# A change to a kernel

A Trainium2 kernel in raw Bass. Each change is traced through the code before it is run; then its result is given, and at the end why.

## The inputs

From the reference program:

~~~python
kernel_name = 'mk_seq_postln_d1_jaxref_r8_f6368e'
_drawn_inputs = setup_inputs
def setup_inputs(seed: int=0):
    np.random.seed(seed)
    _w = jnp.asarray
    def _L0_attn_setup():
        import jax, jax.numpy as jnp
        import numpy as np
        N_HEAD = 16
        N_EMBD = 128
        key = jax.random.key(seed)
        k1, k2 = jax.random.split(key)
        x = jax.random.normal(k1, (2, 256, N_EMBD), dtype=jnp.float32)
        w_qkv = jax.random.normal(k2, (N_EMBD, 3 * N_EMBD), dtype=jnp.float32) * N_EMBD ** (-0.5)
        return {'x': x, 'w_qkv': w_qkv}
    _L0_attn_in = _L0_attn_setup()
    def _L0_ffn_setup():
        import jax, jax.numpy as jnp
        import numpy as np
        DIM = 128
        HIDDEN = 384
        SCALE = 1.0 / 127.0
        def _dequant(w_int, dtype):
            return w_int.astype(dtype) * jnp.asarray(SCALE, dtype)
        key = jax.random.key(seed)
        k_x, k_g, k_u, k_d = jax.random.split(key, 4)
        x = jax.random.normal(k_x, (4, 256, DIM), dtype=jnp.float32)
        w_gate = jax.random.randint(k_g, (HIDDEN, DIM), -127, 128, dtype=jnp.int32)
        w_up = jax.random.randint(k_u, (HIDDEN, DIM), -127, 128, dtype=jnp.int32)
        w_down = jax.random.randint(k_d, (DIM, HIDDEN), -127, 128, dtype=jnp.int32)
        return {'x': x, 'w_gate': w_gate, 'w_up': w_up, 'w_down': w_down}
    _L0_ffn_in = _L0_ffn_setup()
    _d = {'L0_attn_x': _L0_attn_in['x'], 'L0_attn_w_qkv': _L0_attn_in['w_qkv'], 'L0_ffn_w_gate': _L0_ffn_in['w_gate'], 'L0_ffn_w_up': _L0_ffn_in['w_up'], 'L0_ffn_w_down': _L0_ffn_in['w_down']}
    _x0 = _d['L0_attn_x']
    _d['L0_attn_x'] = jax.random.normal(jax.random.fold_in(jax.random.key(seed), 1), (8, 512, 128), dtype=_x0.dtype)
    del _x0
    return _d
def setup_inputs(seed=0):
    import zlib
    import numpy as np
    out = dict(_drawn_inputs(seed))
    spreads = {}
    factors = {}
    for name, (base, spread) in spreads.items():
        noise = np.random.default_rng([zlib.crc32(name.encode()), seed]).standard_normal(out[name].shape)
        drawn = base * np.exp(spread * noise) if base else spread * noise
        out[name] = jnp.asarray(drawn.astype(out[name].dtype))
    for name, factor in factors.items():
        out[name] = (out[name] * factor).astype(out[name].dtype)
    return out
~~~

## The kernel

This version passes the check below.

~~~python
from contextlib import ExitStack
import concourse.bass as bass
from concourse import mybir
F32 = mybir.dt.float32
F32R = mybir.dt.float32r
BF16 = mybir.dt.bfloat16
I32 = mybir.dt.int32
ALU = mybir.AluOpType
ACT = mybir.ActivationFunctionType
AX = mybir.AxisListType
P = 128
B, T, C = 8, 512, 128
H, D = 16, 8
HID = 384
NB = T // P
HG = 4
NG = H // HG
GROUPS = B * NG
SLOTS = 5
UNITS = 2 * SLOTS
TERMS = 4
KD = TERMS * D
KM = KD + 1
KS = KD + 3
MX = 10
LAG = 2
VW = 32
MASKED = -3.0e38
SM_SCALE = 1.0 / float(D) ** 0.5
W_SCALE = 1.0 / 127.0
EPS = 1e-5
HC = HID // P
SCR = 16 * 4
LOADED = 16 * 4
NM_LOADED = 16 * 2
def key_block_place(hh, j):
    return ((hh, 0), (HG + hh, 0), (2 * HG + hh % 2, 256 * (hh // 2)), (HG + hh, 384))[j]
def max_blocks(k):
    if k < HG:
        return [(k, 3, 0)]
    if k < 2 * HG:
        return [(k - HG, 2, 0), (k - HG, 0, 384)]
    return [(k - 2 * HG, 1, 0), (k - 2 * HG + 2, 1, 256)]
MX_PLACE = (0, 1, 2, 3, 6, 7, 8, 9, 10, 11)
NM_PLACE = 4
OT_PLACE = 5
def attention_ffn(nc, x, w_qkv, w_gate, w_up, w_down, out):
    ctx = ExitStack()
    with ctx:
        def sb(name, shape, dt):
            return ctx.enter_context(nc.sbuf_tensor(name, shape, dt))
        def sem(name):
            return ctx.enter_context(nc.semaphore(name))
        psum = ctx.enter_context(nc.psum_tensor("psum", [P, 8, 512], F32))
        st_ps = [psum[:, 0:2, :], psum[:, 2:4, :]]
        mx_ps = [psum[:, 4, :], psum[:, 5, :], psum[:, 6, :]]
        pv_ps = psum[:, 7, :]
        identf = sb("identf", [P, P], F32)
        tri_f = sb("tri_f", [P, 4, P], F32)
        tri = sb("tri", [P, 4, P], BF16)
        wqkv = sb("wqkv", [P, 3 * C], F32)
        wraw = sb("wraw", [P, 3, HID], I32)
        wdeq = sb("wdeq", [P, 3, HID], F32)
        wT = sb("wT", [P, 3, HID], F32)
        xa = [sb(f"xa{u}", [P, NB, C], F32) for u in range(2)]
        xT = sb("xT", [P, T], F32)
        res = sb("res", [P, B * NB, C], F32)
        parts = sb("parts", [P, 2, 2, T], F32)
        qx = [sb(f"qx{u}", [P, 2 * NG, T], F32) for u in range(2)]
        kx = [sb(f"kx{u}", [P, 2 * NG, T], F32) for u in range(2)]
        vx = [sb(f"vx{u}", [P, NB * H * VW + VW // 2], F32) for u in range(2)]
        nm = [sb(f"nm{u}", [P, HG, 8], F32) for u in range(2)]
        nm_parts = sb("nm_parts", [P, P], F32)
        nm_T = [sb(f"nm_T{u}", [2 * HG * NB, P], F32) for u in range(2)]
        pt = [sb(f"pt{u}", [P, UNITS, 512], F32) for u in range(2)]
        oT = sb("oT", [P, T], F32)
        rsum = sb("rsum", [P, 2 * NB * HG], F32)
        attn = sb("attn", [P, NB, C], F32)
        scr_q = [nc.dram_tensor(f"scr_q{u}", (H * D, TERMS, T), F32, kind="Internal").ap() for u in range(2)]
        scr_k = [nc.dram_tensor(f"scr_k{u}", (H * D, TERMS, T), F32, kind="Internal").ap() for u in range(2)]
        stats = sb("stats", [P, 2, NB, 6], F32)
        mv = sb("mv", [P, 2, NB, 2], F32)
        veps = sb("veps", [P, 2, NB], F32)
        rstd = sb("rstd", [P, 2, NB], F32)
        minus_half = sb("minus_half", [P, NB], F32)
        x1 = [sb(f"x1_{u}", [P, NB, C], F32) for u in range(2)]
        x1T = [sb(f"x1T{u}", [P, T], F32) for u in range(2)]
        sg = [sb(f"sg{u}", [P, T], F32) for u in range(2)]
        hid = sb("hid", [P, HC, T], F32)
        r2 = sb("r2", [P, NB, C], F32)
        yo = [sb(f"yo{u}", [P, NB, C], F32) for u in range(2)]
        x_in = [sem(f"x_in{u}") for u in range(2)]
        res_in = sem("res_in")
        w_in = sem("w_in")
        wff_in = sem("wff_in")
        ident_made = sem("ident_made")
        tri_step = sem("tri_step")
        tri_made = sem("tri_made")
        rows_set = sem("rows_set")
        v_zeroed = sem("v_zeroed")
        v_ones = sem("v_ones")
        small_set = sem("small_set")
        pool_gate = sem("pool_gate")
        dve_gate = sem("dve_gate")
        xt_made = sem("xt_made")
        xt_copied = sem("xt_copied")
        q_made = sem("q_made")
        k_made = sem("k_made")
        v_made = sem("v_made")
        v_copied = sem("v_copied")
        hi_made = sem("hi_made")
        lo_made = sem("lo_made")
        scr_written = sem("scr_written")
        qk_loaded = [[sem(f"qk_loaded{u}{g}") for g in range(NG)] for u in range(2)]
        mx_full = sem("mx_full")
        mx_reduced = sem("mx_reduced")
        nm_made = sem("nm_made")
        nm_hi = sem("nm_hi")
        nm_split = sem("nm_split")
        nm_turned = sem("nm_turned")
        nm_copied = sem("nm_copied")
        nm_loaded = sem("nm_loaded")
        st_full = sem("st_full")
        exp_done = sem("exp_done")
        diag_done = sem("diag_done")
        pv_done = sem("pv_done")
        ot_copied = sem("ot_copied")
        o_turned = sem("o_turned")
        rs_made = sem("rs_made")
        attn_made = sem("attn_made")
        res_made = sem("res_made")
        out_stored = [sem(f"out_stored{u}") for u in range(2)]
        wff_deq = sem("wff_deq")
        wff_turned = sem("wff_turned")
        wff_copied = sem("wff_copied")
        st1_made = sem("st1_made")
        mv1_made = sem("mv1_made")
        ve1_made = sem("ve1_made")
        rstd1_made = sem("rstd1_made")
        x1_made = sem("x1_made")
        x1_turned = sem("x1_turned")
        x1t_copied = sem("x1t_copied")
        gate_full = sem("gate_full")
        up_full = sem("up_full")
        silu_done = sem("silu_done")
        hid_made = sem("hid_made")
        y_full = sem("y_full")
        r2_made = sem("r2_made")
        st2_made = sem("st2_made")
        mv2_made = sem("mv2_made")
        ve2_made = sem("ve2_made")
        rstd2_made = sem("rstd2_made")
        yo_made = sem("yo_made")
        x_v = x.rearrange("b (n p) c -> b p n c", p=P)
        out_v = out.rearrange("b (n p) c -> b p n c", p=P)
        def bodies(eng, body):
            with eng.Fori(0, (B - 2) // 2) as i:
                for u in range(2):
                    body(i, u, True, True)
            body((B - 2) // 2, 0, False, True)
            body((B - 2) // 2, 1, False, False)
        def fills(i, u, n):
            return i + (u + n // NG) // 2 + 1, (u + n // NG) % 2
        def whole_batches(eng, step):
            step(0, 0, True, False)
            with eng.Fori(0, (B - 4) // 2) as i:
                step(2 * i + 1, 1, False, False)
                step(2 * i + 2, 0, False, False)
            step(B - 3, 1, False, False)
            step(B - 2, 0, False, False)
            step(B - 1, 1, False, True)
        block = ctx.enter_context(nc.Block())
        @block.sync
        def _(sp):
            def x_of(b):
                return x_v[bass.ds(b, 1)].rearrange("a p n c -> (a p) n c")
            def write_parts(b, u):
                for n, scr in enumerate((scr_q[u], scr_k[u])):
                    for part, made in enumerate((hi_made, lo_made)):
                        sp.wait_ge(made, 2 * b + n + 1)
                        terms = (scr[:, 2 * part:2 * part + 2, :], scr[:, part::2, :])[n]
                        sp.dma_start(terms, parts[:, n, part, :].unsqueeze(1).to_broadcast([P, 2, T])).then_inc(scr_written, 16)
            def read_rows(b, u, g):
                half, par = g // 2, g % 2
                sp.wait_ge(scr_written, SCR * b + SCR)
                for dst, scr in ((qx[u], scr_q[u]), (kx[u], scr_k[u])):
                    src = scr.rearrange("(a e y d) r t -> a y (d r) e t", a=2, e=2, y=4, d=D)
                    for f in range(2):
                        sp.dma_start(dst[64 * f:64 * f + KD, 2 * g:2 * g + 2, :],
                                     src[half, 2 * f + par]).then_inc(qk_loaded[u][g], 16)
            def load_negmax(m, u, g):
                sp.wait_ge(nm_copied, m + 1)
                for f in range(2):
                    sp.dma_start(qx[u][64 * f + KM:64 * f + KS, 2 * g:2 * g + 2, :]
                                 .rearrange("r e (i q) -> r (e i) q", q=P),
                                 nm_T[g % 2][16 * f:16 * f + 16, :]).then_inc(nm_loaded, 16)
            for u in range(2):
                sp.sem_inc(out_stored[u], 16)
            sp.dma_start(xa[0][:], x_of(0)).then_inc(x_in[0], 16)
            sp.dma_start(wqkv[:], w_qkv).then_inc(w_in, 16)
            sp.dma_start(xa[1][:], x_of(1)).then_inc(x_in[1], 16)
            for n, w in enumerate((w_gate, w_up)):
                sp.dma_start(wraw[:, n, :].rearrange("p (c d) -> p c d", c=HC),
                             w.rearrange("(c p) d -> p c d", p=P)).then_inc(wff_in, 16)
            sp.dma_start(wraw[:, 2, :], w_down).then_inc(wff_in, 16)
            write_parts(0, 0)
            sp.wait_ge(rows_set, 2)
            for g in range(NG):
                read_rows(0, 0, g)
            write_parts(1, 1)
            sp.wait_ge(rows_set, 4)
            load_negmax(0, 0, 0)
            for g in range(2):
                read_rows(1, 1, g)
            load_negmax(1, 0, 1)
            def body(i, u, prep, more):
                b = 2 * i + u
                for n in range(NG):
                    if more or n + 2 < NG:
                        load_negmax(NG * b + n + 2, fills(i, u, n + 2)[1], (n + 2) % NG)
                    if n == 0:
                        if prep:
                            sp.wait_ge(xt_made, b + 1)
                            sp.dma_start(xa[u][:], x_of(b + 2)).then_inc(x_in[u], 16)
                        sp.dma_start(res[:, bass.ds(NB * b, NB), :], x_of(b)).then_inc(res_in, 16)
                        if more:
                            for g in (2, 3):
                                sp.wait_ge(st_full, SLOTS * NG * b)
                                read_rows(b + 1, 1 - u, g)
                    if n == 2 and prep:
                        for g in range(NG):
                            sp.wait_ge(qk_loaded[u][g], LOADED * fills(i, u, 0)[0])
                        write_parts(b + 2, u)
                    if n == 3 and prep:
                        sp.wait_ge(st_full, SLOTS * NG * b + SLOTS * 2)
                        for g in range(2):
                            read_rows(b + 2, u, g)
            bodies(sp, body)
            with sp.Fori(0, B // 2) as i:
                for u in range(2):
                    sp.wait_ge(yo_made, NB * 2 * i + NB * (u + 1))
                    sp.dma_start(out_v[bass.ds(2 * i + u, 1)].rearrange("a p n c -> (a p) n c"),
                                 yo[u][:]).then_inc(out_stored[u], 16)
            for u in range(2):
                sp.wait_ge(out_stored[u], 16 + 16 * (B // 2))
        @block.tensor
        def _(pe):
            turn = [0]
            def next_pair():
                turn[0] += 1
                return st_ps[(turn[0] - 1) % 2]
            def transposes4(dst, src):
                for n in range(NB):
                    last = pe.transpose(dst[:, P * n:P * n + P], src[:, P * n:P * n + P], identf[:])
                return last
            def turn_x(b, i, u, dst):
                pe.wait_ge(x_in[u], 16 * i + 16)
                transposes4(dst, xa[u][:].rearrange("p n c -> p (n c)")).then_inc(xt_made, 1)
            def project_qk(b, pair):
                pe.wait_ge(xt_copied, b + 1)
                for n in range(2):
                    pe.matmul(pair[:, n, :], wqkv[:, C * n:C * n + C], xT[:],
                              start=True, stop=True).then_inc((q_made, k_made)[n], 1)
            def project_v(b, dst):
                pe.wait_ge(xt_copied, b + 1)
                for n in range(NB):
                    last = pe.matmul(dst[:, C * n:C * n + C], xT[:, P * n:P * n + P], wqkv[:, 2 * C:3 * C],
                                     start=True, stop=True)
                last.then_inc(v_made, 1)
            def turn_negmax(m):
                pe.wait_ge(nm_split, m + 1)
                pe.transpose(mx_ps[NM_PLACE % 3][:, 0:P], nm_parts[:], identf[:]).then_inc(nm_turned, 1)
            def turn_out(hf):
                pe.wait_ge(ot_copied, hf + 2)
                transposes4(mx_ps[OT_PLACE % 3], oT[:]).then_inc(o_turned, 1)
            def scores(u, g, s):
                pair = next_pair()
                for bank in (2 * s, 2 * s + 1):
                    blocks = [(hh, j) for hh in range(HG) for j in range(NB) if key_block_place(hh, j)[0] == bank]
                    for n, (hh, j) in enumerate(blocks):
                        col, width, at = key_block_place(hh, j)[1], T - P * j, 64 * (hh % 2)
                        last = pe.matmul(pair[:, bank % 2, col:col + width],
                                         kx[u][at:at + KS, 2 * g + hh // 2, P * j:P * j + P].bitcast(F32R),
                                         qx[u][at:at + KS, 2 * g + hh // 2, P * j:T].bitcast(F32R),
                                         start=(n == 0), stop=(n == len(blocks) - 1), skip_group_check=True)
                last.then_inc(st_full, 1)
            def maxima(u, g, k):
                bank, at = mx_ps[MX_PLACE[k] % 3], 64 * (k % 2)
                blocks = max_blocks(k)
                for n, (hh, i, col) in enumerate(blocks):
                    width = P * (i + 1)
                    pe.matmul(bank[:, col:col + width],
                              qx[u][at:at + KM, 2 * g + hh // 2, P * i:P * i + P].bitcast(F32R),
                              kx[u][at:at + KM, 2 * g + hh // 2, 0:width].bitcast(F32R),
                              start=(n == 0), stop=False, skip_group_check=True)
                diag = [(col + P * i) // P for _, i, col in blocks]
                diagonal = bank.rearrange("p (m c) -> p m c", c=P)[:, diag[0]:NB:max(1, diag[-1] - diag[0]), :]
                for part in range(2):
                    dst = diagonal[:, :, 64 * part:64 * part + 64]
                    mask = tri[at:at + 64, 2 + part, 0:64 * len(diag)].rearrange("p (m c) -> p m c", c=64)
                    last = pe.matmul(dst, tri[at:at + 64, part, :], mask, start=False, stop=(part == 1),
                                     skip_group_check=True)
                last.then_inc(mx_full, 1)
            def values(G, u, g, j):
                half, par = g // 2, g % 2
                pe.wait_ge(diag_done, NB * G + (1, 2, 4, 3)[j])
                for hh in range(HG):
                    bank, col = key_block_place(hh, j)
                    at = (j * H + 8 * half + 2 * hh + par) * VW + (VW // 2) * (1 - par)
                    last = pe.matmul(pv_ps[VW * hh:VW * hh + VW, P * j:T], vx[u][:, at:at + VW],
                                     pt[g % 2][:, bank, col:col + T - P * j], start=(j == 0 and par == 0),
                                     stop=(j == NB - 1 and par == 1), skip_group_check=True)
                if j == NB - 1:
                    last.then_inc(pv_done, 1)
            def group(G, S=None, M=None, NM=None, PV=None, X=None, OT=None):
                for s in range(SLOTS):
                    if S is not None:
                        u, g, freed = S
                        if s == 0:
                            pe.wait_ge(nm_loaded, NM_LOADED * G + NM_LOADED)
                            for sem_, value in freed:
                                pe.wait_ge(sem_, value)
                        elif s == SLOTS - 1 and X is not None:
                            pe.wait_ge(exp_done, SLOTS * G + SLOTS - 1)
                        elif not (isinstance(G, int) and G == 0 and s == 1):
                            pe.wait_ge(exp_done, SLOTS * G + s - 1)
                        else:
                            pe.wait_ge(wff_copied, 3)
                        scores(u, g, s)
                    if M is not None:
                        m, um, gm, filled = M
                        if s == 0:
                            pe.wait_ge(qk_loaded[um][gm], LOADED * filled)
                        for k in (2 * s, 2 * s + 1):
                            if not (isinstance(m, int) and m == 0 and k < 3):
                                if k == 5 and NM is not None:
                                    pe.wait_ge(nm_copied, NM + 1)
                                elif k == 6 and OT is not None:
                                    pe.wait_ge(attn_made, OT + 2)
                                elif k != 5:
                                    pe.wait_ge(mx_reduced, MX * m + (-2, -1, 0, 1, 4, 0, 3, 5, 6, 7)[k])
                            maxima(um, gm, k)
                    if s == 1 and NM is not None:
                        pe.wait_ge(mx_reduced, MX * M[0] + 2 if M is not None else MX * GROUPS)
                        turn_negmax(NM)
                    if s == 2 and OT is not None:
                        pe.wait_ge(mx_reduced, MX * M[0] + 3 if M is not None else MX * GROUPS)
                        turn_out(OT)
                    if PV is not None and s in (1, 2, 4):
                        b, u, n = PV
                        if s == 1:
                            pe.wait_ge(exp_done, SLOTS * (G - 1) + SLOTS)
                            if n == 0:
                                pe.wait_ge(v_copied, b + 1)
                            if n % 2 == 0:
                                pe.wait_ge(ot_copied, 2 * b + n // 2 + 1)
                        for j in {1: (0,), 2: (1,), 4: (2, 3)}[s]:
                            values(G - 1, u, n, j)
                    if s == 3 and X is not None:
                        pe.wait_ge(exp_done, SLOTS * G + 3)
                        X(next_pair())
            pe.wait_ge(ident_made, 1)
            pair = next_pair()
            turn_x(0, 0, 0, pair[:, 0, :])
            pe.wait_ge(w_in, 16)
            project_qk(0, next_pair())
            pair = next_pair()
            project_v(0, pair[:, 0, :])
            turn_x(1, 0, 1, pair[:, 1, :])
            pe.wait_ge(lo_made, 2)
            project_qk(1, next_pair())
            pe.wait_ge(wff_deq, 3)
            pe.wait_ge(v_copied, 1)
            pe.wait_ge(xt_copied, 2)
            pair = next_pair()
            for n in range(3):
                if n == 2:
                    pe.wait_ge(lo_made, 4)
                    pair = next_pair()
                for c in range(HC):
                    last = pe.transpose(pair[:, n % 2, P * c:P * c + P], wdeq[:, n, P * c:P * c + P], identf[:])
                last.then_inc(wff_turned, 1)
            pe.wait_ge(rows_set, 2)
            pe.wait_ge(tri_made, 4)
            group(-2, M=(0, 0, 0, 1))
            group(-1, M=(1, 0, 1, 1), NM=0)
            group(0, S=(0, 0, [(wff_copied, 2)]), M=(2, 0, 2, 1), NM=1)
            pe.wait_ge(rows_set, 4)
            def body(i, u, prep, more):
                b = 2 * i + u
                def take_v_x(pair):
                    project_v(b + 1, pair[:, 0, :])
                    if prep:
                        turn_x(b + 2, i + 1, u, pair[:, 1, :])
                for n in range(NG):
                    G = NG * b + n + 1
                    S = M = X = None
                    if more or n + 1 < NG:
                        freed = [(exp_done, SLOTS * G - 1)]
                        if n == 1 and more:
                            freed = [(v_copied, b + 2)] + ([(xt_copied, b + 3)] if prep else [])
                        if n == 2 and prep:
                            freed = [(lo_made, 2 * b + 6)]
                        S = (fills(i, u, n + 1)[1], (n + 1) % NG, freed)
                    if more or n + 1 + LAG < NG:
                        filled, um = fills(i, u, n + 1 + LAG)
                        M = (G + LAG, um, (n + 1 + LAG) % NG, filled)
                    if n == 0 and more:
                        X = take_v_x
                    if n == 1 and prep:
                        def X(pair):
                            project_qk(b + 2, pair)
                    group(G, S, M, G + 1 if more or n + 2 < NG else None, (b, u, n), X,
                          None if n % 2 else 2 * b + n // 2 - 1)
            bodies(pe, body)
            pe.wait_ge(attn_made, 2 * B)
            turn_out(2 * B - 1)
            def turn_x1(c, u):
                pe.wait_ge(x1_made, NB * c + NB)
                if not (isinstance(c, int) and c == 0):
                    pe.wait_ge(x1t_copied, c)
                transposes4(psum[:, 0, :], x1[u][:].rearrange("p n c -> p (n c)")).then_inc(x1_turned, 1)
            def ffn(c, u, first, last_one):
                pe.wait_ge(x1t_copied, c + 1)
                for m in range(HC):
                    k = HC * u + m
                    if not (first and m < 2):
                        pe.wait_ge(silu_done, HC * c + m - 1)
                        pe.wait_ge(hid_made, HC * c + m - 1)
                    pe.matmul(psum[:, 1 + k % 2, :], wT[:, 0, P * m:P * m + P], x1T[u][:],
                              start=True, stop=True).then_inc(gate_full, 1)
                    pe.matmul(psum[:, 3 + k % 2, :], wT[:, 1, P * m:P * m + P], x1T[u][:],
                              start=True, stop=True).then_inc(up_full, 1)
                if not last_one:
                    turn_x1(c + 1, 1 - u)
                if not first:
                    pe.wait_ge(r2_made, c)
                for m in range(HC):
                    pe.wait_ge(hid_made, HC * c + m + 1)
                    for n in range(NB):
                        last = pe.matmul(psum[:, 5, C * n:C * n + C], hid[:, m, P * n:P * n + P],
                                         wT[:, 2, P * m:P * m + P], start=(m == 0 and n == 0),
                                         stop=(m == HC - 1 and n == NB - 1), skip_group_check=True)
                last.then_inc(y_full, 1)
            turn_x1(0, 0)
            whole_batches(pe, ffn)
        @block.scalar
        def _(act):
            copy = ACT.Copy
            turn = [0]
            def next_pair():
                turn[0] += 1
                return st_ps[(turn[0] - 1) % 2]
            def copy_xt(b, src):
                act.wait_ge(xt_made, b + 1)
                if not (isinstance(b, int) and b == 0):
                    act.wait_ge(k_made, b)
                    act.wait_ge(v_made, b)
                act.activation(xT[:], src, copy).then_inc(xt_copied, 1)
            def first_parts(b, pair):
                for n in range(2):
                    act.wait_ge((q_made, k_made)[n], b + 1)
                    if n == 0 and not (isinstance(b, int) and b == 0):
                        act.wait_ge(scr_written, SCR * b)
                    act.activation(parts[:, n, 0, :].bitcast(F32R), pair[:, n, :], copy).then_inc(hi_made, 1)
            def copy_v(b, u, src):
                act.wait_ge(v_made, b + 1)
                if not (isinstance(b, int) and b < 2):
                    act.wait_ge(pv_done, NG * b - NG)
                v_at = vx[u][:, 0:NB * H * VW].rearrange("p (n h w) -> p n h w", n=NB, h=H)
                act.activation(v_at[:, :, :, VW // 2:VW // 2 + D], src.rearrange("p (n h d) -> p n h d", n=NB, h=H),
                               copy).then_inc(v_copied, 1)
            def exp_slot(G, g, s):
                act.wait_ge(st_full, SLOTS * G + s + 1)
                if s == 0 and not (isinstance(G, int) and G < 2):
                    act.wait_ge(pv_done, G - 1)
                act.activation(pt[g % 2][:, 2 * s:2 * s + 2, :], next_pair(), ACT.Exp,
                               scale=SM_SCALE).then_inc(exp_done, 1)
            def copy_negmax(m, g):
                act.wait_ge(nm_turned, m + 1)
                if not (isinstance(m, int) and m < 2):
                    act.wait_ge(nm_loaded, NM_LOADED * (m - 1))
                act.activation(nm_T[g % 2][:], mx_ps[NM_PLACE % 3][0:2 * HG * NB, 0:P], copy).then_inc(nm_copied, 1)
            def copy_out(hf):
                act.wait_ge(pv_done, 2 * hf + 2)
                act.wait_ge(o_turned, hf + 1)
                act.activation(oT[:], pv_ps, copy).then_inc(ot_copied, 1)
            copy_xt(0, next_pair()[:, 0, :])
            first_parts(0, next_pair())
            pair = next_pair()
            act.wait_ge(v_ones, 2)
            copy_v(0, 0, pair[:, 0, :])
            copy_xt(1, pair[:, 1, :])
            first_parts(1, next_pair())
            pair = next_pair()
            for n in range(3):
                if n == 2:
                    pair = next_pair()
                act.wait_ge(wff_turned, n + 1)
                act.activation(wT[:, n, :], pair[:, n % 2, 0:HID], copy).then_inc(wff_copied, 1)
            copy_negmax(0, 0)
            for s in range(SLOTS):
                exp_slot(0, 0, s)
                if s == 1:
                    copy_negmax(1, 1)
            def body(i, u, prep, more):
                b = 2 * i + u
                for n in range(NG):
                    G = NG * b + n + 1
                    for s in range(SLOTS):
                        if more or n + 1 < NG:
                            exp_slot(G, (n + 1) % NG, s)
                        if s == 1 and (more or n + 2 < NG):
                            copy_negmax(G + 1, n)
                        if s == 3:
                            if n == 0 and more:
                                pair = next_pair()
                                copy_v(b + 1, 1 - u, pair[:, 0, :])
                                if prep:
                                    copy_xt(b + 2, pair[:, 1, :])
                            if n == 1 and prep:
                                first_parts(b + 2, next_pair())
                    if n % 2 == 1:
                        copy_out(2 * b + n // 2)
            bodies(act, body)
            def copy_x1t(c, u):
                act.wait_ge(x1_turned, c + 1)
                if not (isinstance(c, int) and c < 2):
                    act.wait_ge(up_full, HC * c - HC)
                act.activation(x1T[u][:], psum[:, 0, :], copy).then_inc(x1t_copied, 1)
            def ffn(c, u, first, last_one):
                for m in range(HC):
                    k = HC * u + m
                    act.wait_ge(gate_full, HC * c + m + 1)
                    if not (first and m < 2):
                        act.wait_ge(hid_made, HC * c + m - 1)
                    act.activation(sg[k % 2][:], psum[:, 1 + k % 2, :], ACT.Silu).then_inc(silu_done, 1)
                if not last_one:
                    copy_x1t(c + 1, 1 - u)
            copy_x1t(0, 0)
            whole_batches(act, ffn)
        @block.vector
        def _(dve):
            turn = [0]
            def low_parts(b, pair):
                for n in range(2):
                    dve.wait_ge(hi_made, 2 * b + n + 1)
                    dve.tensor_tensor(parts[:, n, 1, :].bitcast(F32R), pair[:, n, :], parts[:, n, 0, :],
                                      ALU.subtract).then_inc(lo_made, 1)
            def reduce_group(M, g, after_k5=None, after_k7=None):
                best = nm[g % 2]
                for k in range(MX):
                    if k == 6 and after_k5 is not None:
                        after_k5()
                    if k == 8 and after_k7 is not None:
                        after_k7()
                    if k == 0 and not (isinstance(M, int) and M < 2):
                        dve.wait_ge(nm_split, M - 1)
                    dve.wait_ge(mx_full, MX * M + k + 1)
                    bank = mx_ps[MX_PLACE[k] % 3]
                    if k < HG:
                        dst, src = best[:, k, 6:7], bank
                    elif k < 2 * HG:
                        dst, src = best[:, k - HG, 0:4], bank.rearrange("p (j c) -> p j c", j=4)
                    else:
                        dst = best[:, k - 2 * HG::2, 4]
                        src = bank.rearrange("p (e c) -> p e c", e=2)
                    dve.tensor_reduce(dst, src, AX.X, ALU.max, negate=True).then_inc(mx_reduced, 1)
                dve.wait_ge(mx_reduced, MX * M + 2 * HG)
                dve.tensor_reduce(best[:, :, 5], best[:, :, 0:3], AX.X, ALU.min).then_inc(nm_made, 1)
            def normalise(hf, half, b):
                dve.wait_ge(o_turned, hf + 2)
                turned = mx_ps[OT_PLACE % 3]
                dve.reciprocal(rsum[:], turned.rearrange("p (r w) -> p r w", w=VW // 2)[:, :, D]).then_inc(rs_made, 1)
                if half == 0:
                    dve.wait_ge(res_made, b + 1)
                dve.wait_ge(rs_made, hf + 2)
                dve.tensor_tensor(attn[:, :, 64 * half:64 * half + 64].rearrange("p n (r d) -> p n r d", d=D),
                                  turned.rearrange("p (n r w) -> p n r w", n=NB, w=VW // 2)[:, :, :, 0:D],
                                  rsum[:].rearrange("p (n r) -> p n r", n=NB).unsqueeze(3)
                                  .to_broadcast([P, NB, 2 * HG, D]), ALU.mult).then_inc(attn_made, 1)
            dve.memset(qx[0][:], 0.0).then_inc(rows_set, 1)
            dve.memset(oT[:], 1.0).then_inc(ot_copied, 1)
            low_parts(0, st_ps[1])
            low_parts(1, st_ps[1])
            for M in range(LAG + 1):
                reduce_group(M, M)
            turn[0] = 6 + SLOTS
            def body(i, u, prep, more):
                b = 2 * i + u
                for n in range(NG):
                    G = NG * b + n + 1
                    last = not more and n + 1 == NG
                    def normalise_half():
                        normalise(2 * b + n // 2 - 1, (n // 2 + 1) % 2, b)
                    def next_low_parts():
                        low_parts(b + 2, st_ps[turn[0] % 2])
                    turn[0] += SLOTS - 1
                    if more or n + 1 + LAG < NG:
                        reduce_group(G + LAG, (n + 1 + LAG) % NG, None if n % 2 else normalise_half,
                                     next_low_parts if n == 1 and prep else None)
                    elif n % 2 == 0:
                        normalise_half()
                    turn[0] += 1
                    if n == 0 and more or n == 1 and prep:
                        turn[0] += 1
            bodies(dve, body)
            def norm_stats(src, k, st_made, mv_made, count):
                for n in range(NB):
                    dve.bn_stats(stats[:, k, n, :], src(n)).then_inc(st_made, 1)
                dve.wait_ge(st_made, count)
                dve.sem_inc(dve_gate, 1)
                for n in range(NB):
                    dve.bn_aggr(mv[:, k, n, :], stats[:, k, n, :]).then_inc(mv_made, 1)
            def stats1(c):
                dve.wait_ge(res_made, c + 2)
                if not (isinstance(c, int) and c == 0):
                    dve.wait_ge(ve1_made, c)
                    dve.wait_ge(x1_made, NB * c)
                norm_stats(lambda n: res[:, bass.ds(NB * c + n, 1), :].rearrange("p a c -> p (a c)"), 0, st1_made,
                           mv1_made, NB * c + NB)
            def norm1(c, u):
                dve.wait_ge(rstd1_made, c + 1)
                if not (isinstance(c, int) and c < 2):
                    dve.wait_ge(x1_turned, c - 1)
                    dve.wait_ge(r2_made, c - 1)
                for n in range(NB):
                    dve.tensor_scalar(x1[u][:, n, :], res[:, bass.ds(NB * c + n, 1), :].rearrange("p a c -> p (a c)"),
                                      mv[:, 0, n, 0:1], rstd[:, 0, n:n + 1], ALU.subtract, ALU.mult).then_inc(x1_made, 1)
            def ffn(c, u, first, last_one):
                for m in range(HC):
                    k = HC * u + m
                    dve.wait_ge(silu_done, HC * c + m + 1)
                    dve.wait_ge(up_full, HC * c + m + 1)
                    if not first and m == 0:
                        dve.wait_ge(y_full, c)
                    dve.tensor_tensor(hid[:, m, :], psum[:, 3 + k % 2, :], sg[k % 2][:], ALU.mult).then_inc(hid_made, 1)
                    if m == 0 and not last_one:
                        norm1(c + 1, 1 - u)
                if not (last_one or isinstance(c, int) and c == B - 2):
                    stats1(c + 2)
                dve.wait_ge(y_full, c + 1)
                if not first:
                    dve.wait_ge(yo_made, NB * c)
                dve.tensor_tensor(r2[:].rearrange("p n c -> p (n c)"), psum[:, 5, :],
                                  x1[u][:].rearrange("p n c -> p (n c)"), ALU.add).then_inc(r2_made, 1)
                dve.wait_ge(r2_made, c + 1)
                norm_stats(lambda n: r2[:, n, :], 1, st2_made, mv2_made, NB * c + NB)
            stats1(0)
            norm1(0, 0)
            stats1(1)
            normalise(2 * B - 1, 1, B - 1)
            whole_batches(dve, ffn)
        @block.gpsimd
        def _(pool):
            pool.sem_inc(res_made, 1)
            pool.memset(identf[:], 0.0).then_inc(small_set, 1)
            pool.wait_ge(small_set, 1)
            pool.affine_select(out=identf[:], in_=identf[:], pattern=[[-1, P]], compare_op=ALU.not_equal, fill=1.0,
                               base=0, channel_multiplier=1).then_inc(ident_made, 1)
            pool.memset(tri_f[:], 0.0).then_inc(small_set, 1)
            pool.wait_ge(ident_made, 1)
            pool.memset(kx[0][:], 1.0).then_inc(rows_set, 1)
            pool.wait_ge(small_set, 2)
            pool.wait_ge(rows_set, 2)
            n = 0
            for f in range(2):
                half = tri_f[64 * f:64 * f + 64]
                for part in range(2):
                    pool.affine_select(out=half[:, part, :], in_=half[:, part, :], pattern=[[-1, P]],
                                       compare_op=ALU.not_equal, fill=1.0, base=64 * part,
                                       channel_multiplier=1).then_inc(tri_step, 1)
                    for m in range(2):
                        keys = half[:, 2 + part, 64 * m:64 * m + 64]
                        pool.affine_select(out=keys, in_=keys, pattern=[[-1, 64]], compare_op=ALU.is_ge, fill=MASKED,
                                           base=0, channel_multiplier=1).then_inc(tri_step, 1)
                n += 6
                pool.wait_ge(tri_step, n)
                pool.affine_select(out=half[:, 3, :], in_=half[:, 3, :], pattern=[[0, P]], compare_op=ALU.not_equal,
                                   fill=MASKED, base=-63, channel_multiplier=1).then_inc(tri_step, 1)
                row = half[:, 1, 0:64]
                pool.affine_select(out=row, in_=row, pattern=[[0, 64]], compare_op=ALU.not_equal,
                                   fill=1.0, base=-63, channel_multiplier=1).then_inc(tri_step, 1)
                last = half[:, 1, 64:P]
                pool.affine_select(out=last, in_=last, pattern=[[1, 64]], compare_op=ALU.not_equal,
                                   fill=0.0, base=-126, channel_multiplier=1).then_inc(tri_step, 1)
                n += 3
            pool.wait_ge(tri_step, n)
            for part in range(4):
                pool.tensor_scalar(tri[:, part, :], tri_f[:, part, :], 1.0, 0.0, ALU.mult, ALU.add).then_inc(tri_made, 1)
            pool.memset(minus_half[:], -0.5).then_inc(small_set, 1)
            pool.memset(nm_parts[:], 0.0).then_inc(small_set, 1)
            for u in range(2):
                pool.memset(vx[u][:], 0.0).then_inc(v_zeroed, 1)
                pool.wait_ge(v_zeroed, u + 1)
                pool.memset(vx[u][:, 0:NB * H * VW].rearrange("p (s w) -> p s w", w=VW)[:, :, VW // 2 + D:VW // 2 + D + 1],
                            1.0).then_inc(v_ones, 1)
            pool.wait_ge(wff_in, 48)
            for n in range(3):
                pool.tensor_scalar(wdeq[:, n, :], wraw[:, n, :], W_SCALE, 0.0, ALU.mult, ALU.add).then_inc(wff_deq, 1)
            pool.wait_ge(wff_deq, 3)
            pool.memset(qx[1][:], 0.0).then_inc(rows_set, 1)
            pool.memset(kx[1][:], 1.0).then_inc(rows_set, 1)
            pool.wait_ge(rows_set, 4)
            pool.wait_ge(small_set, 4)
            def split_negmax(M, g):
                def rows(part):
                    return nm_parts[:, 0:32].rearrange("p (f r e i) -> p e f r i", f=2, r=2, e=2)[:, :, :, part, :]
                best = nm[g % 2][:, :, 3:7].rearrange("p (e f) i -> p e f i", e=2)
                pool.wait_ge(nm_made, M + 1)
                pool.wait_ge(mx_reduced, MX * M + MX)
                if not (isinstance(M, int) and M == 0):
                    pool.wait_ge(nm_turned, M)
                pool.sem_inc(pool_gate, 1)
                pool.tensor_scalar(rows(0).bitcast(F32R), best, 1.0, 0.0, ALU.mult, ALU.add).then_inc(nm_hi, 1)
                pool.wait_ge(nm_hi, M + 1)
                pool.tensor_tensor(rows(1), best, rows(0), ALU.subtract).then_inc(nm_split, 1)
            def clear_diagonal(G, g, s):
                for j in {1: (0,), 3: (1, 3), 4: (2,)}[s]:
                    bank, col = key_block_place(0, j)
                    step = 256 if j == 2 else 512
                    blocks = (pt[g % 2][:].rearrange("p b q -> p (b q)")[:, 512 * bank:512 * bank + HG * step]
                              .rearrange("p (h q) -> p h q", h=HG)[:, :, col:col + P])
                    pool.wait_ge(exp_done, SLOTS * G + s + 1)
                    pool.sem_inc(pool_gate, 1)
                    pool.affine_select(out=blocks, in_=blocks, pattern=[[0, HG], [1, P]], compare_op=ALU.is_ge,
                                       fill=0.0, base=0, channel_multiplier=-1).then_inc(diag_done, 1)
            def add_attention(b):
                pool.wait_ge(res_in, 16 * b + 16)
                pool.wait_ge(attn_made, 2 * b + 3)
                x_b = res[:, bass.ds(NB * b, NB), :]
                pool.tensor_tensor(x_b, x_b, attn[:], ALU.add).then_inc(res_made, 1)
            split_negmax(0, 0)
            split_negmax(1, 1)
            for s in (1, 3, 4):
                clear_diagonal(0, 0, s)
            split_negmax(2, 0)
            def body(i, u, prep, more):
                b = 2 * i + u
                for n in range(NG):
                    G = NG * b + n + 1
                    if more or n + 1 < NG:
                        for s in (1, 3, 4):
                            clear_diagonal(G, (n + 1) % NG, s)
                    if more or n + 1 + LAG < NG:
                        split_negmax(G + LAG, (n + 1 + LAG) % NG)
                if more:
                    add_attention(b)
            bodies(pool, body)
            def inverse_deviation(c, k, mv_made, ve_made, rstd_made):
                pool.wait_ge(mv_made, NB * c + NB)
                pool.sem_inc(pool_gate, 1)
                pool.tensor_scalar(veps[:, k, :], mv[:, k, :, 1], 1.0, EPS, ALU.mult, ALU.add).then_inc(ve_made, 1)
                pool.wait_ge(ve_made, c + 1)
                pool.tensor_tensor(rstd[:, k, :], veps[:, k, :], minus_half[:], ALU.pow).then_inc(rstd_made, 1)
            def norm2(c, u):
                pool.wait_ge(rstd2_made, c + 1)
                if not (isinstance(c, int) and c < 2):
                    pool.wait_ge(out_stored[u], 8 * (c - u) + 16)
                pool.sem_inc(pool_gate, 1)
                for n in range(NB):
                    pool.tensor_scalar(yo[u][:, n, :], r2[:, n, :], mv[:, 1, n, 0:1], rstd[:, 1, n:n + 1],
                                       ALU.subtract, ALU.mult).then_inc(yo_made, 1)
            def ffn(c, u, first, last_one):
                if not (last_one or isinstance(c, int) and c == B - 2):
                    inverse_deviation(c + 2, 0, mv1_made, ve1_made, rstd1_made)
                inverse_deviation(c, 1, mv2_made, ve2_made, rstd2_made)
                norm2(c, u)
            inverse_deviation(0, 0, mv1_made, ve1_made, rstd1_made)
            inverse_deviation(1, 0, mv1_made, ve1_made, rstd1_made)
            add_attention(B - 1)
            whole_batches(pool, ffn)
_INS = ["L0_attn_x", "L0_attn_w_qkv", "L0_ffn_w_gate", "L0_ffn_w_up", "L0_ffn_w_down"]
def kernel(**inputs):
    import numpy as np
    import concourse.bacc as bacc
    from concourse.bass_utils import run_bass_kernel_spmd
    nc = bacc.Bacc("TRN2", target_bir_lowering=False, num_devices=1)
    arrays, args = {}, []
    for name in _INS:
        a = np.ascontiguousarray(inputs[name])
        arrays[name] = a
        args.append(nc.dram_tensor(name, a.shape, mybir.dt.from_np(a.dtype), kind="ExternalInput").ap())
    out = nc.dram_tensor("out", (B, T, C), F32, kind="ExternalOutput").ap()
    attention_ffn(nc, *args, out)
    return run_bass_kernel_spmd(nc, [arrays], core_ids=[0]).results[0]["out"]
~~~

## The check

Each version is built for the chip and then run in the instruction-level simulator with its race detector on. The run must end, and the outputs must be finite and agree with the reference within bounds. A version can fail by a data race, a semaphore race, a deadlock, NaN or inf, wrong values, a read of memory that it has not written, or a refusal by the build. The simulator fills memory that was never written with NaN and refuses most reads of bytes that still belong to an earlier tile.

## Change 1, to the kernel above

~~~diff
--- before.py
+++ after.py
@@ -207,12 +207,12 @@
             sp.wait_ge(rows_set, 2)
             for g in range(NG):
                 read_rows(0, 0, g)
+            load_negmax(0, 0, 0)
+            load_negmax(1, 0, 1)
             write_parts(1, 1)
             sp.wait_ge(rows_set, 4)
-            load_negmax(0, 0, 0)
             for g in range(2):
                 read_rows(1, 1, g)
-            load_negmax(1, 0, 1)
             def body(i, u, prep, more):
                 b = 2 * i + u
                 for n in range(NG):
@@ -367,24 +367,24 @@
             pair = next_pair()
             project_v(0, pair[:, 0, :])
             turn_x(1, 0, 1, pair[:, 1, :])
+            pe.wait_ge(rows_set, 2)
+            pe.wait_ge(tri_made, 4)
+            group(-2, M=(0, 0, 0, 1))
+            pe.wait_ge(wff_deq, 3)
             pe.wait_ge(lo_made, 2)
-            project_qk(1, next_pair())
-            pe.wait_ge(wff_deq, 3)
-            pe.wait_ge(v_copied, 1)
-            pe.wait_ge(xt_copied, 2)
             pair = next_pair()
             for n in range(3):
                 if n == 2:
-                    pe.wait_ge(lo_made, 4)
+                    pe.wait_ge(v_copied, 1)
+                    pe.wait_ge(xt_copied, 2)
                     pair = next_pair()
                 for c in range(HC):
                     last = pe.transpose(pair[:, n % 2, P * c:P * c + P], wdeq[:, n, P * c:P * c + P], identf[:])
                 last.then_inc(wff_turned, 1)
-            pe.wait_ge(rows_set, 2)
-            pe.wait_ge(tri_made, 4)
-            group(-2, M=(0, 0, 0, 1))
             group(-1, M=(1, 0, 1, 1), NM=0)
-            group(0, S=(0, 0, [(wff_copied, 2)]), M=(2, 0, 2, 1), NM=1)
+            def take_qk(pair):
+                project_qk(1, pair)
+            group(0, S=(0, 0, [(wff_copied, 2)]), M=(2, 0, 2, 1), NM=1, X=take_qk)
             pe.wait_ge(rows_set, 4)
             def body(i, u, prep, more):
                 b = 2 * i + u
@@ -397,6 +397,8 @@
                     S = M = X = None
                     if more or n + 1 < NG:
                         freed = [(exp_done, SLOTS * G - 1)]
+                        if n == 0:
+                            freed = freed + [(lo_made, 2 * b + 4)]
                         if n == 1 and more:
                             freed = [(v_copied, b + 2)] + ([(xt_copied, b + 3)] if prep else [])
                         if n == 2 and prep:
@@ -488,10 +490,9 @@
             copy_xt(0, next_pair()[:, 0, :])
             first_parts(0, next_pair())
             pair = next_pair()
+            copy_xt(1, pair[:, 1, :])
             act.wait_ge(v_ones, 2)
             copy_v(0, 0, pair[:, 0, :])
-            copy_xt(1, pair[:, 1, :])
-            first_parts(1, next_pair())
             pair = next_pair()
             for n in range(3):
                 if n == 2:
@@ -503,6 +504,8 @@
                 exp_slot(0, 0, s)
                 if s == 1:
                     copy_negmax(1, 1)
+                if s == 3:
+                    first_parts(1, next_pair())
             def body(i, u, prep, more):
                 b = 2 * i + u
                 for n in range(NG):
@@ -582,9 +585,9 @@
             dve.memset(qx[0][:], 0.0).then_inc(rows_set, 1)
             dve.memset(oT[:], 1.0).then_inc(ot_copied, 1)
             low_parts(0, st_ps[1])
-            low_parts(1, st_ps[1])
-            for M in range(LAG + 1):
-                reduce_group(M, M)
+            reduce_group(0, 0)
+            reduce_group(1, 1)
+            reduce_group(2, 2, after_k7=lambda: low_parts(1, st_ps[1]))
             turn[0] = 6 + SLOTS
             def body(i, u, prep, more):
                 b = 2 * i + u
~~~

### Trace

1. The diff, hunk by hunk.
 - Sync: `load_negmax(0, 0, 0)` and `load_negmax(1, 0, 1)` move ahead of `write_parts(1, 1)`. Touches nm_copied, nm_loaded, qx[0], parts, scr_q[1]/scr_k[1].
 - PE prologue: `group(-2)` moves before the weight transposes, those lose one pair turn, and `project_qk(1, ...)` becomes the X of `group(0)`. Touches psum banks 0-6, lo_made, v_copied, xt_copied, wff_turned.
 - PE body: at `n == 0`, `freed` gains `(lo_made, 2 * b + 4)`.
 - ACT prologue: `copy_xt(1)` goes before the wait on v_ones and `copy_v`; `first_parts(1)` leaves this place.
 - ACT: `first_parts(1, next_pair())` now follows `exp_slot(0, 0, 3)`.
 - DVE: `low_parts(1, st_ps[1])` becomes the `after_k7` of `reduce_group(2, 2, ...)`.

2. Do PE, ACT and DVE still agree on the pairs? PE turns: 1 turn_x(0) pair 0; 2 qk(0) pair 1; 3 v(0) and x(1) pair 0; 4 weights 0 and 1 pair 1; 5 weight 2 pair 0; scores s=0..3 take turns 6..9, on pairs 1, 0, 1, 0; X takes turn 10, pair 1; s=4 takes turn 11, pair 0. ACT makes the same eleven calls in the same order, with first_parts(1) on turn 10. DVE reads `st_ps[1]` for qk(1), which is pair 1, and `turn[0] = 6 + SLOTS` is 11. They agree.

3. Are the pairs free when rewritten? Turn 4 needs qk(0) consumed: `pe.wait_ge(lo_made, 2)` covers DVE, which itself waited on hi_made. Turn 5 needs v(0) and x(1) out: `v_copied, 1` and `xt_copied, 2`. Scores s=0 on pair 1 need weights 0 and 1: `wff_copied, 2`. s=1 on pair 0 takes the `else` branch, `wff_copied, 3`. s=2 and s=3 wait for exp_done 1 and 2. X waits for `SLOTS * G + 3` = 3, so the exp of s=2 is off pair 1. s=4 has X set and waits for exp_done 4, so pair 0 is free. Each reuse is closed.

4. Group 1, s=0, takes turn 12, pair 1, still holding qk(1). At b=0 the new wait is lo_made 2*0+4 = 4, which is low_parts(0) plus low_parts(1). That is the right guard here.

5. Could the new prologue order stall?
 - load_negmax(0) needs nm_copied 1, from copy_negmax(0) after the wff copies; PE turns that negmax in group(-1), after issuing the weight transposes. Nothing there needs batch 1.
 - load_negmax(1) needs nm_copied 2, after exp s=1. Group 0 s=0 needs only nm_loaded 32, load 0's total.
 - In group 0, k=5 waits nm_copied 2 at s=2, after scores s=1 were issued, so ACT can get there.
 - X at s=3 comes after maxima k=6 and 7; ACT reaches first_parts(1) after exp 4; its `scr_written` wait is 64, met by write_parts(0).
 - DVE does k=0..7 of group 2, then low_parts(1), then k=8. PE's k=8 and k=9 wait for mx_reduced 26 and 27, given by reductions k=5 and k=6, before that callback. PE does not wait on lo_made 4 until group 1.
 - write_parts(1, 1) then gets hi_made 3, 4 and lo_made 3, 4. read_rows(1, 1, ·) gets scr_written 128.
 The prologue runs on.

6. Is there a race on xT or parts? copy_xt(1) waits `k_made` 1 and `v_made` 1, so the old xT readers are done, and project_qk(1) waits xt_copied 2. Swapping it with copy_v changes no wait: they read banks 1 and 0 of pair 0. The first halves of parts are rewritten after scr_written 64, and DVE's low halves follow hi_made, which ACT raised after that wait. The Trainium skill's DMA page says that only the full increment means the data landed; 64 is four DMAs of 16, all those issued so far on that semaphore. load_negmax writes rows 33-34 of each 64-row half of qx[0], while maxima read rows 0-32. No race shows.

7. Now the new body wait on a middle trip and the last. The producers of lo_made are `low_parts(0, ...)`, `low_parts(1, ...)` and `next_low_parts`, which runs `low_parts(b + 2, ...)` only `if n == 1 and prep`. Each call increments twice.
 - `bodies` runs `eng.Fori(0, (B - 2) // 2)`, i = 0..2 with u = 0, 1, so b = 0..5 with prep True. Then b = 6 with (prep, more) = (False, True), and b = 7 with (False, False).
 - Low parts therefore run for batches 0..7, and lo_made ends at 16.

8. Middle trip, b=3, n=0: the wait is 10, batches 0..4. Batch 4's low parts came during body b=2 at n=1, so it is met. At b=6 the wait is 16; batch 7's parts came during body b=5 at n=1. Met, at the final value.

9. Last trip, b=7, n=0: is S built at all with more False? The condition is `if more or n + 1 < NG`: 0 + 1 < 4 holds, so yes. Then `if n == 0: freed = freed + [(lo_made, 2 * b + 4)]` has no test of `more`, and gives 2*7 + 4 = 18. The following `n == 1` and `n == 2` branches do not replace it. `group` executes `for sem_, value in freed: pe.wait_ge(sem_, value)` at s=0 of G = 29. lo_made cannot pass 16, and no other line of the kernel increments it.

10. What stands behind that wait? PE stops before `scores` for group 29, so st_full stays at 145. ACT's `exp_slot(29, 1, 0)` waits for st_full 146. PV of group 28, the turn of the output and the whole feed-forward phase lie behind PE. No engine can add two increments to lo_made: DVE has no `low_parts` left, as prep is False for b=6 and b=7.

11. Forecast. The regrouped prologue holds: its riskiest access, qk(1) in pair 1 until group 1, is guarded by lo_made 4. The fault is that the same guard is unrolled into the final batch, where it asks for 18 of a semaphore whose total is 16. It is met on every schedule, and no earlier race or wrong read was found. The run should stop with PE waiting for ever in batch 7, the other engines behind it.

Verdict before the run: it deadlocks (chance of passing: 2 in 100).

### Result

The version deadlocked.

~~~text
DeadlockException: Deadlock detected!
simulate(): machine quiescent with 22 timeline(s) still parked — deadlock:
  core 0 I-2237: parked on SemWait { wait: SyncWait { sync_type: semaphore, id: 121, ant_name: Some("lo_made"), wait_mode: sem_ge_imm, wait_value: Some(18), wait_reg: None }, receive_overhead_ns: 29 }
  core 0 I-3155: parked on SemWait { wait: SyncWait { sync_type: semaphore, id: 139, ant_name: Some("st_full"), wait_mode: sem_ge_imm, wait_value: Some(146), wait_reg: None }, receive_overhead_ns: 4 }
  core 0 I-339: parked on SemWait { wait: SyncWait { sync_type: semaphore, id: 137, ant_name: Some("nm_copied"), wait_mode: sem_ge_imm, wait_value: Some(31), wait_reg: None }, receive_overhead_ns: 0 }
  core 0 I-3941: parked on SemWait { wait: SyncWait { sync_type: semaphore, id: 131, ant_name: Some("mx_full"), wait_mode: sem_ge_imm, wait_value: Some(311), wait_reg: None }, receive_overhead_ns: 7 }
[cut]
~~~

## Trying a fix

Step 9 found this fault: I-2237 is PE at group 29, waiting for `lo_made` 18 where 16 is the total. `st_full` 146, `nm_copied` 31 and `mx_full` 311 are followers in batch 7. The added guard must exist only where `more` holds; the list is cut.

~~~diff
--- before.py
+++ after.py
@@ -398,5 +398,5 @@
                     if more or n + 1 < NG:
                         freed = [(exp_done, SLOTS * G - 1)]
-                        if n == 0:
+                        if n == 0 and more:
                             freed = freed + [(lo_made, 2 * b + 4)]
                         if n == 1 and more:
~~~

Only b=7 loses the wait; b=0 keeps `lo_made` 4 and b=6 keeps 16, both reachable. Group 29 needs no such guard: group 28 has no X, and `exp_done` 144 still frees its pair. The moved prologue ran through to batch 7, and the tail and the feed-forward phase are the passing version's code. A race reported only at the end, or wrong values that the deadlock hid, is the small remaining risk. Chance of passing: 94 in 100.

The patched version passed the check.

The pass confirms that the added wait was the only obstacle the check could see, and that the moved prologue holds there; the patched version was not run on a chip. It is a cure, and nothing of the change is given up. For b = 1 to 6 the kept wait is already met by the `n == 2 and prep` guard of the batch before, so, by the code, a single `pe.wait_ge(lo_made, 4)` beside the `pe.wait_ge(rows_set, 4)` on PE would do as well (not run).

## Why change 1 failed

The rule that decides the case comes from the code: a wait may not exceed the increments that exist. Before the change, `pe.wait_ge(lo_made, 4)` stood in the prologue ahead of the weight 2 transposes, and the body's own guard on this semaphore was under `n == 2 and prep`, so neither could ask for a batch that is never made.

A chip would hang too (not run): the Trainium skill's page on hangs lists unsatisfiable semaphore waits as a cause.

The trace in hindsight. The right cause was reached. Step 9 decided it, with the total counted in step 7; step 10's account of ACT matches the message.

Two false steps. Step 1 says of the weight transposes that "those lose one pair turn"; they still call `next_pair()` twice and only move from turns 5 and 6 to turns 4 and 5, as step 2 counts. Step 5 says of the path to load_negmax(0) "Nothing there needs batch 1". The weight 2 transposes, issued before `group(-1)`, wait `xt_copied, 2`, which `copy_xt(1, ...)` raises from batch 1's x. That copy needs only batch 1's x load and its transposes, and the first projections, so no cycle follows.

The failing run got as far as group 29, so step 5's prologue does not stall in the simulator; the pass of the patched version settles steps 3 and 6 for the simulator only. No step rested on left-out lines.

To carry over. When a wait tied to the next batch is added to a body that is also unrolled for the last batch, compute its value there and compare it with the semaphore's total increments.
